# A change to a kernel

A Trainium2 kernel in raw Bass. Each change is traced through the code before it is run; then its result is given, and at the end why.

## The inputs

The reference program's inputs, by name, type and shape:

~~~text
L0_attn_x: float32 [8, 256, 128]
L0_attn_Wq: float32 [128, 128]
L0_attn_bq: float32 [128]
L0_attn_Wk: float32 [128, 128]
L0_attn_bk: float32 [128]
L0_attn_Wv: float32 [128, 128]
L0_attn_bv: float32 [128]
L0_attn_Wo: float32 [128, 128]
L0_attn_bo: float32 [128]
L0_ffn_gate_w: float32 [16, 128]
L0_ffn_w1: float32 [16, 128, 512]
L0_ffn_w2: float32 [16, 512, 128]
L1_attn_Wq: float32 [128, 128]
L1_attn_bq: float32 [128]
L1_attn_Wk: float32 [128, 128]
L1_attn_bk: float32 [128]
L1_attn_Wv: float32 [128, 128]
L1_attn_bv: float32 [128]
L1_attn_Wo: float32 [128, 128]
L1_attn_bo: float32 [128]
L1_ffn_W1: float32 [128, 512]
L1_ffn_b1: float32 [512]
L1_ffn_W2: float32 [512, 128]
L1_ffn_b2: float32 [128]
~~~

## The kernel

This version passes the check below. Parts that the changes do not touch are left out, as marked.

~~~python
from contextlib import ExitStack
import concourse.bass as bass
from concourse import mybir
F32 = mybir.dt.float32
BF16 = mybir.dt.bfloat16
U32 = mybir.dt.uint32
ALU = mybir.AluOpType
ACT = mybir.ActivationFunctionType
AX_X = mybir.AxisListType.X
P = 128
BATCH, SEQ, DM = 8, 256, 128
HEADS = 16
HD = DM // HEADS
HV = HD + 1
TILES = BATCH * SEQ // P
TOKENS = TILES * P
CH = 4
CHUNKS = TILES // CH
CT = CH * P
KT = SEQ // P
GROUPS = 4
JH = HEADS // GROUPS
ITERS = BATCH * GROUPS
VW = JH * HV
TOPU = 27
ROUNDS = 4
MASKED = 1024.0
SCALE = HD ** -0.5
EPS = 1e-5
NEG = -3.0e38
EXPERTS, HID = 16, 512
HC = HID // P
CAP = 160
CAPH = CAP // 2
SLOTS = EXPERTS * CAP
RING = 8
XB = 4
ER = TILES * EXPERTS
PARTS = 3
STACK = PARTS * PARTS * HD
def build(nc, x, w0, bqk0, bv0, bo0, gate, w1, w2, w5, bqk1, bv1, bo1, ffw1, ffb1, ffw2, ffb2,
          ident_d, neg_ident_d, hmask_d, cos_d, sin_d, triu_d, rev_d, spill_d, out):
    with ExitStack() as ctx:
        def sb(name, shape, dt=F32):
            return ctx.enter_context(nc.sbuf_tensor(name, shape, dt))
        def sem(name):
            return ctx.enter_context(nc.semaphore(name))
        def pair(name):
            return [sem(f"{name}0"), sem(f"{name}1")]
        dispatched = nc.dram_tensor("dispatched", (SLOTS + TOKENS, DM), F32, kind="Internal").ap()
        parts_d = nc.dram_tensor("parts_d", (BATCH, 2, PARTS, HD, HEADS * SEQ), BF16, kind="Internal").ap()
        expert_out = nc.dram_tensor("expert_out", (SLOTS, DM), F32, kind="Internal").ap()
# ... lines 53 to 84 left out
        qk_all = sb("qk_all", [P, 2, TOKENS])
        q_st = sb("q_st", [P, JH, SEQ])
        v_all = sb("v_all", [P, TILES, GROUPS, VW])
        v_st = sb("v_st", [P, KT, JH, 32])
        ot_sb = sb("ot_sb", [P, SEQ])
        top = sb("top", [P, 2, 4, 8 * ROUNDS])
        peak = sb("peak", [P, 2, 4])
        rest = sb("rest", [P, 4, SEQ])
        mask = sb("mask", [P, 2, 4, SEQ])
        k_st = sb("k_st", [P, JH, SEQ])
        neg_ident = sb("neg_ident", [P, P])
        row_max = sb("row_max", [P, 4, 2])
        negm = sb("negm", [P, 2, 4])
        s_sb = sb("s_sb", [P, 2, 4, SEQ])
        e_sb = sb("e_sb", [P, 2, 4, SEQ])
        pt_sb = sb("pt_sb", [P, 2, 2, KT, SEQ])
        recip = sb("recip", [P, KT, JH])
        hT = sb("hT", [P, 2, HC, CT])
        parts = [hT[:, s].rearrange("p c n -> p (c n)").bitcast(BF16).rearrange("p (a i n) -> p a i n", i=2, n=CT) for s in range(2)]
        left = s_sb[:, 0].rearrange("p u n -> p (u n)").rearrange("p (i n) -> p i n", i=2)
        q_parts = q_st[:, 0:JH // 2, :].rearrange("p j n -> p (j n)").bitcast(BF16).rearrange("p (j n) -> p j n", j=JH)
        logits = sb("logits", [P, TILES, EXPERTS])
        rt = sb("rt", [P, 4, TILES, EXPERTS])
# ... lines 108 to 115 left out
        ps = ctx.enter_context(nc.psum_tensor("ps", [P, 8, 512], F32))
# ... lines 117 to 132 left out
        k_staged = sem("k_staged")
        top_step = sem("top_step")
        peak_done, tops_done, mask_go = sem("peak_done"), sem("tops_done"), sem("mask_go")
        masked = sem("masked")
        max_done = sem("max_done")
        neg_done = pair("neg_done")
        exp_done = pair("exp_done")
        scores_saved = sem("scores_saved")
        probs_T = pair("probs_T")
        pt_done = pair("pt_done")
        pt_done_v = sem("pt_done_v")
# ... lines 144 to 169 left out
        stored = sem("stored")
        block = ctx.enter_context(nc.Block())
        ps_q, ps_k, ps_v, ps_qr, ps_kr = (ps[:, i, :] for i in range(2, 7))
        ps_down = ps[:, 3, :]
        def ps_T(m):
            return ps[:, m % 2, :]
        def ps_qkv0(c):
            own, other = c % 2, 1 - c % 2
            return [ps[:, i, :] for i in ((2, 3, 4) if c == 0 else (other, own, other))]
        def ps_out(L):
            return ps[:, 2 if L else 1, :]
        ps_logits = ps[:, 0, 0:CH * EXPERTS]
        ps_scores0 = ps[:, 2:4, :].rearrange("p a (b n) -> p (a b) n", b=KT)
        def ps_scores(hp):
            return ps[:, 2 * hp:2 * hp + 2, :].rearrange("p a (b n) -> p (a b) n", b=KT)
        ps_o = ps[:, 6, 0:SEQ]
        ps_ctx = ps[:, 7, 0:SEQ]
        def staggered(a, b):
            order = [(a, 0), (a, 1)] + [e for c in range(2, CHUNKS) for e in ((a, c), (b, c - 2))]
            return order + [(b, CHUNKS - 2), (b, CHUNKS - 1)]
        IN0 = [("qkv0", c) for c in range(CHUNKS)]
        OUT0 = [e for c in range(CHUNKS) for e in (("out0", c), ("gates", c))]
        IN1 = [("qkv1", c) for c in range(CHUNKS)]
        OUT1 = staggered("out1", "mlp")
        AT = {e: m for m, e in enumerate(IN0 + OUT0 + IN1 + OUT1)}
        LEAD = 3
        OUT_LAG = 3
        OUT_AT = [(c + 1) * ITERS // CHUNKS - 1 + OUT_LAG for c in range(CHUNKS - 1)]
        LOOPS = list(zip([LEAD] + [i + 2 for i in OUT_AT], OUT_AT + [ITERS]))
        NORMS = {"qkv0": 0, "gates": 1, "qkv1": 2, "mlp": 3}
        @block.sync
        def _(sp):
            rows = x.rearrange("b (t p) d -> p (b t) d", p=P)
            for c in range(CHUNKS):
                sp.dma_start(x_sb[:, c * CH:(c + 1) * CH, :], rows[:, c * CH:(c + 1) * CH, :]).then_inc(x_in[c], 16)
            for dst, src in ((ident[:], ident_d), (neg_ident[:], neg_ident_d), (hmask[:], hmask_d), (wqkvo[0][:], w0), (bqk[0][:], bqk0),
                             (bv_b[0][:], bv0.partition_broadcast(P)), (bo_b[0][:], bo0.partition_broadcast(P))):
                sp.dma_start(dst, src).then_inc(consts_in, 16)
            for dst, src in ((wqkvo[1][:], w5), (bqk[1][:], bqk1), (bv_b[1][:], bv1.partition_broadcast(P)),
                             (bo_b[1][:], bo1.partition_broadcast(P)), (cos_t[:], cos_d), (sin_t[:], sin_d)):
                sp.dma_start(dst, src).then_inc(late_in, 16)
            for dst, src in ((gate_sb[:], gate), (triu[:], triu_d), (rev[:], rev_d), (spill[:], spill_d)):
                sp.dma_start(dst, src).then_inc(route_in, 16)
            for dst, src in ((ffw1_sb[:], ffw1), (ffw2_sb[:], ffw2.rearrange("(c p) d -> p c d", p=P)),
                             (ffb1_sb[:], ffb1), (ffb2_b[:], ffb2.partition_broadcast(P))):
                sp.dma_start(dst, src).then_inc(ff_in, 16)
            for r in range(RING):
                sp.dma_start(w1_ring[:, r], w1[r]).then_inc(w_in[r], 16)
                sp.dma_start(w2_ring[:, r], w2[r].rearrange("(c p) d -> p c d", p=P)).then_inc(w_in[r], 16)
            sp.wait_ge(setup_dve, 2)
            sp.dma_start(dispatched[0:SLOTS, :].rearrange("(a p) d -> p a d", p=P), zero_rows[:].unsqueeze(1).to_broadcast([P, SLOTS // P, DM])).then_inc(zeroed, 16)
            sp.wait_ge(scattered, 16 * TILES)
            def load_rows(i, s):
                e0 = i * RING + s * XB
                sp.dma_start(xg[:, s], dispatched[bass.ds(e0 * CAP, XB * CAP), :].rearrange("(a p) d -> p a d", p=CAPH))\
                    .then_inc(xg_in[s], 16)
            def store_rows(i, r):
                e = i * RING + r
                sp.wait_ge(y_saved, i * RING + r + 1)
                sp.dma_start(expert_out[bass.ds(e * CAP, CAP), :].rearrange("(a p) d -> p a d", p=CAPH), y_sb[:, r])\
                    .then_inc(y_out, 16)
# ... lines 231 to 239 left out
            for c in range(CHUNKS):
                sp.wait_ge(part_made, PARTS * (c + 1))
                for b in (2 * c, 2 * c + 1):
# ... lines 243 to 247 left out
                    if b >= 2:
                        sp.wait_ge(scores_done[1], 2 * GROUPS * (b - 1))
                    if b:
                        sp.wait_ge(stack_in, 16 * 4 * b)
# ... lines 252 to 262 left out
            sp.wait_ge(stored, 16 * CHUNKS)
        @block.gpsimd
        def _(pool):
            nc.gpsimd.memset(neg_half[:], -0.5).then_inc(setup_done, 1)
            nc.gpsimd.memset(v_st[:], 0.0).then_inc(setup_done, 1)
            nc.gpsimd.memset(v_all[:], 1.0).then_inc(setup_done, 1)
            def rstd(n, c):
                pool.wait_ge(ln_step, (CH + 1) * (n * CHUNKS + c + 1))
                if n == 0 and c == 0:
                    pool.wait_ge(setup_done, 1)
                cs = slice(c * CH, (c + 1) * CH)
                nc.gpsimd.tensor_tensor(ln_rstd[:, cs], ln_ve[:, cs], neg_half[:, cs], ALU.pow).then_inc(rstd_done, 1)
            def add_bias(n, c, bias):
                pool.wait_ge(normed, CH * (n * CHUNKS + c + 1))
                xs = x_sb[:, c * CH:(c + 1) * CH, :]
                nc.gpsimd.tensor_tensor(xs, xs, bias[:].unsqueeze(1).to_broadcast([P, CH, DM]), ALU.add).then_inc(bias_added, 1)
            def spread(dst, i, it, hp):
                b, g = it // GROUPS, it % GROUPS
                src = qk_all[:, i, bass.ds(b * SEQ, SEQ)].unsqueeze(1).to_broadcast([P, 2, SEQ])
                m = hmask[:, bass.ds(g * JH + 2 * hp, 2)].unsqueeze(2).to_broadcast([P, 2, SEQ])
                return nc.gpsimd.tensor_tensor(dst[:, 2 * hp:2 * hp + 2, :], src, m, ALU.mult)
            def stage_q(it, hp):
                if it is not first:
                    pool.wait_ge(scores_done[0], 2 * it + hp - 1)
                spread(q_st, 0, it, hp).then_inc(q_staged[0], 1)
            def stack_row(it):
                return it // GROUPS % 2 * (2 * HEADS) + it % GROUPS * JH
            def stage_stacked(it, hp):
                if hp == 0:
                    pool.wait_ge(stack_in, 16 * 4 * (it // GROUPS + 1))
                if it is not first:
                    pool.wait_ge(scores_done[1], 2 * it + hp - 1)
                nc.gpsimd.tensor_copy(q_parts[:, 2 * hp:2 * hp + 2, :], stack[:, bass.ds(stack_row(it) + 2 * hp, 2), :])\
                    .then_inc(q_staged[1], 1)
            def leave(c, a):
                pool.wait_ge(part_made, PARTS * c + a + 1)
                whole = qk_all[:, :, c * CT:(c + 1) * CT] if a == 0 else left
                nc.gpsimd.tensor_tensor(left, whole, parts[c % 2][:, a], ALU.subtract).then_inc(left_made, 1)
            def stage_k(it, hp):
                if it is not first:
                    pool.wait_ge(probs_T[0], 2 * (2 * it + hp - 1))
                spread(k_st, 1, it, hp).then_inc(k_staged, 1)
            def masks(it, hp):
                n = 2 * it + hp
                pool.wait_ge(peak_done, n + 1)
                if it is not first:
                    pool.wait_ge(probs_T[0], 2 * (n - 1))
                pool.wait_ge(tops_done, 4 * n + 4)
                pool.sem_inc(mask_go, 1)
                for u in range(4):
                    nc.gpsimd.tensor_scalar(mask[:, hp, u, :], s_sb[:, hp, u, :], top[:, hp, u, TOPU - 1:TOPU], peak[:, hp, u:u + 1],
                                            ALU.is_lt, ALU.add).then_inc(masked, 1)
            def stage_v(L, it):
                b, g = it // GROUPS, it % GROUPS
                if it is not first:
                    pool.wait_ge(pv_done[L], 2 * it)
                nc.gpsimd.tensor_copy(
                    v_st[:, :, :, 0:HV],
                    v_all[:, bass.ds(b * KT, KT), bass.ds(g, 1), :].rearrange("p t a (j d) -> p t (a j) d", d=HV),
                ).then_inc(v_staged[L], 1)
            first = 0
            def serve0():
                pool.wait_ge(q_saved[0], 1)
                pool.wait_ge(k_saved[0], 1)
                pool.wait_ge(v_saved[0], CH)
                pool.wait_ge(setup_done, 3)
                def half(it, hp, values, following):
                    if following is not None:
                        stage_q(following, hp)
                    stage_k(it, hp)
                    if values is not None and hp == 0:
                        stage_v(0, values)
                    masks(it, hp)
                def step(it):
                    half(it, 0, it - 1, it + 1)
                    half(it, 1, it - 1, it + 1)
                stage_q(first, 0)
                stage_q(first, 1)
                for it in range(LEAD):
                    for hp in range(2):
                        n = 2 * it + hp
                        half(it, hp, it - 1 if it else None, it + 1)
                        if n + 2 < CHUNKS:
                            rstd(0, n + 2)
                        if n < CHUNKS:
                            add_bias(0, n, bo_b[0])
                pool.wait_ge(q_saved[0], CHUNKS)
                pool.wait_ge(k_saved[0], CHUNKS)
                pool.wait_ge(v_saved[0], TILES)
                for c, (start, end) in enumerate(LOOPS):
                    with pool.Fori(start, min(end, ITERS - 1)) as it:
                        step(it)
                    if c < len(OUT_AT):
                        step(end)
                        rstd(1, c)
                        step(end + 1)
                half(ITERS - 1, 0, ITERS - 2, None)
                half(ITERS - 1, 1, ITERS - 2, None)
                stage_v(0, ITERS - 1)
            def serve1():
                pool.wait_ge(q_saved[1], CHUNKS)
                pool.wait_ge(v_saved[1], TILES)
                def step(it, values):
                    stage_stacked(it, 0)
                    stage_stacked(it, 1)
                    if values is not None:
                        stage_v(1, values)
                step(first, None)
                step(1, first)
                done = 2
                for c in range(1, CHUNKS):
                    for a in range(PARTS):
                        step(done + a, done + a - 1)
                        if a:
                            leave(c, a - 1)
                    end = ITERS if c == CHUNKS - 1 else c * ITERS // CHUNKS
                    with pool.Fori(done + PARTS, end) as it:
                        step(it, it - 1)
                    done = end
                stage_v(1, ITERS - 1)
            rstd(0, 0)
            rstd(0, 1)
            pool.wait_ge(consts_in, 16 * 7)
            serve0()
            rstd(1, CHUNKS - 1)
            pool.wait_ge(zeroed, 16)
            pool.wait_ge(slots_ready, 2)
            for t in range(TILES):
                pool.indirect_dma_start(dispatched[:, :], bass.IndirectOffsetOnAxis(slot_idx[:, t:t + 1], 0),
                                        xn_all[:, t, :], None).then_inc(scattered, 16)
            for r in range(RING):
                pool.wait_ge(ey_done, r + 1)
# ... lines 395 to 398 left out
            for t in range(TILES):
                pool.indirect_dma_start(xn_all[:, t, :], None, expert_out[:, :],
                                        bass.IndirectOffsetOnAxis(back_idx[:, t:t + 1], 0)).then_inc(gathered[t // CH], 16)
            for c in range(CHUNKS):
# ... lines 403 to 417 left out
        def _(act):
            def save_rowsT(use, c):
                m = AT[use, c]
                act.wait_ge(rows_T, m + 1)
                nc.scalar.activation(rowsT[:, m % 2, :], ps_T(m), ACT.Copy).then_inc(rowsT_saved, 1)
            def save_q(c):
                act.wait_ge(proj_done[0], 3 * c + 1)
                nc.scalar.activation(qk_all[:, 0, c * CT:(c + 1) * CT], ps_qkv0(c)[0], ACT.Identity, bias=bqk[0][:, 0:1]).then_inc(q_saved[0], 1)
            def save_rope_q(c):
                if c:
                    act.wait_ge(q_saved[1], c)
                for i, p in enumerate((ps_q, ps_qr)):
                    act.wait_ge(proj_done[1], 5 * c + 1 + i)
                    nc.scalar.activation(rope_t[:, i, 0, :], p, ACT.Identity, bias=bqk[1][:, 2 * i:2 * i + 1]).then_inc(rope_q, 1)
            def part(c, a):
                if a == 0:
                    act.wait_ge(q_saved[1], c + 1)
                    act.wait_ge(k_saved[1], c + 1)
                    if c >= 2:
                        act.wait_ge(parts_out, 16 * 4 * PARTS * (c - 1))
                else:
                    act.wait_ge(left_made, (PARTS - 1) * c + a)
                whole = qk_all[:, :, c * CT:(c + 1) * CT] if a == 0 else left
                nc.scalar.activation(parts[c % 2][:, a], whole, ACT.Copy).then_inc(part_made, 1)
            def save_logits(c):
                act.wait_ge(logits_done, c + 1)
                nc.scalar.activation(logits[:, c * CH:(c + 1) * CH, :], ps_logits.rearrange("p (t e) -> p t e", e=EXPERTS),
                                     ACT.Copy).then_inc(logits_saved, 1)
            def save_hidden(c):
                for i in range(2):
                    act.wait_ge(h_done, HC * c + i + 1)
                    nc.scalar.activation(hT[:, c % 2, i, :], ps[:, 4 + i, :], ACT.Relu, bias=ffb1_sb[:, i:i + 1]).then_inc(h_saved_a, 1)
            after = {"qkv0": save_q, "gates": save_logits, "qkv1": save_rope_q, "mlp": save_hidden}
            def walk(entries):
                save_rowsT(*entries[0])
                for e, following in zip(entries, entries[1:] + [None]):
                    if following:
                        save_rowsT(*following)
                    if e[0] in after:
                        after[e[0]](e[1])
                    if e == ("qkv1", 1):
                        for a in range(PARTS):
                            part(0, a)
            def exps(L, it, hp):
                n = 2 * it + hp
                act.wait_ge(neg_done[L], n + 1)
                if it is not first:
                    act.wait_ge(probs_T[L], 2 * (2 * it + hp - 2) + 2)
                src = ps_scores(hp)
                for u in range(4):
                    nc.scalar.activation(e_sb[:, hp, u, :], src[:, u, :], ACT.Exp,
                                         bias=negm[:, hp, u:u + 1], scale=SCALE).then_inc(exp_done[L], 1)
            def save_scores(it, hp):
                act.wait_ge(scores_done[0], 2 * it + hp + 1)
                if it is not first:
                    act.wait_ge(masked, 4 * (2 * it + hp - 1))
                nc.scalar.activation(s_sb[:, hp], ps_scores0, ACT.Copy).then_inc(scores_saved, 1)
            def top_exps(it, hp):
                n = 2 * it + hp
                for jj in range(2):
                    act.wait_ge(probs_T[0], 2 * n + jj + 1)
                    if it is not first:
                        act.wait_ge(pv_done[0], n - 1)
                    nc.scalar.activation(pt_sb[:, hp, jj].rearrange("p a n -> p (a n)"), ps[:, 4 + jj, :], ACT.Exp, scale=SCALE)\
                        .then_inc(pt_done[0], 1)
            def attention0():
                def first_half(it):
                    save_scores(it, 0)
                    if it is not first:
                        top_exps(it - 1, 0)
                    if it is not first and it is not second:
                        save_ot(0, it - 2)
                def second_half(it):
                    save_scores(it, 1)
                    if it is not first:
                        top_exps(it - 1, 1)
                second = 1
                for n in range(2 * LEAD):
                    (second_half if n % 2 else first_half)(n // 2)
                    if 1 <= n - 1 < CHUNKS:
                        save_rowsT("qkv0", n - 1)
                        save_q(n - 1)
                for c, (start, end) in enumerate(LOOPS):
                    with act.Fori(start, end) as it:
                        first_half(it)
                        second_half(it)
                    if c < len(OUT_AT):
                        first_half(end)
                        second_half(end)
                        save_rowsT("out0", c)
                        first_half(end + 1)
                        second_half(end + 1)
                        save_rowsT("gates", c)
                        save_logits(c)
# ... lines 512 to 515 left out
            def save_pt(it, hp):
                n = 2 * it + hp
                act.wait_ge(probs_T[1], 2 * n + 1)
                if it is not first:
                    act.wait_ge(pv_done[1], n - 1)
                nc.scalar.activation(pt_sb[:, hp, 0].rearrange("p a n -> p (a n)"), ps[:, 4, :], ACT.Copy).then_inc(pt_done[1], 1)
            def save_ot(L, it):
                act.wait_ge(pv_done[L], 2 * it + 2)
                if it is not first:
                    act.wait_ge(ctx_T[L], it)
                nc.scalar.activation(ot_sb[:], ps_o, ACT.Copy).then_inc(ot_saved[L], 1)
            first = 0
            def attention1():
                def step(it, prev, before_prev):
                    if before_prev is not None:
                        save_ot(1, before_prev)
                    exps(1, it, 0)
                    if prev is not None:
                        save_pt(prev, 1)
                    exps(1, it, 1)
                    save_pt(it, 0)
                step(first, None, None)
                step(1, first, None)
                done = 2
                for c in range(1, CHUNKS):
                    for a in range(PARTS):
                        step(done + a, done + a - 1, done + a - 2)
                        part(c, a)
                    end = ITERS if c == CHUNKS - 1 else c * ITERS // CHUNKS
                    with act.Fori(done + PARTS, end) as it:
                        step(it, it - 1, it - 2)
                    done = end
                save_ot(1, ITERS - 2)
                save_pt(ITERS - 1, 1)
# ... lines 550 to 559 left out
            def save_y(e):
                act.wait_ge(ey_done, e + 1)
                if e >= RING:
                    act.wait_ge(y_out, 16 * (e - RING + 1))
                nc.scalar.activation(y_sb[:, e % RING].rearrange("p a d -> p (a d)"),
                                     ps[0:CAPH, 6 + e % 2, 0:2 * DM], ACT.Copy).then_inc(y_saved, 1)
# ... lines 566 to 580 left out
        def _(pe):
            first = 0
            def turn_rows(use, c):
                m = AT[use, c]
                if use in NORMS:
                    pe.wait_ge(normed, CH * (NORMS[use] * CHUNKS + c + 1))
                if m >= 2:
                    pe.wait_ge(rowsT_saved, m - 1)
                for t in range(CH):
                    mm = nc.tensor.transpose(ps_T(m)[:, t * P:(t + 1) * P], xn_all[:, c * CH + t, :], ident[:])
                mm.then_inc(rows_T, 1)
            def qkv(L, c, rT, tile):
                w = wqkvo[L]
                if L and c:
                    pe.wait_ge(q_saved[1], c)
                    pe.wait_ge(k_saved[1], c)
# ... lines 597 to 609 left out
            def project(L, c, tile):
                if L and c:
                    pe.wait_ge(res_done[1], c)
                for t in range(CH):
                    mm = nc.tensor.matmul(ps_out(L)[:, t * P:(t + 1) * P], tile(t), wqkvo[L][:, 3, :], start=True, stop=True)
                mm.then_inc(out_done[L], 1)
            def gates(c, tile):
                for t in range(CH):
                    mm = nc.tensor.matmul(ps_logits[:, t * EXPERTS:(t + 1) * EXPERTS], tile(t), gate_sb[:], start=True, stop=True)
                mm.then_inc(logits_done, 1)
            def beside(use, c):
                if use == "qkv0":
                    pe.wait_ge(k_saved[0], c)
                    pe.wait_ge(v_saved[0], CH * c)
                elif use == "out0":
                    if c:
                        pe.wait_ge(logits_saved, c)
                    pe.wait_ge(ctx_done[0], (c + 1) * ITERS // CHUNKS)
                elif use == "gates":
                    pe.wait_ge(res_done[0], c + 1)
                turn_rows(use, c)
                product(use, c)
            def mlp(c, rT):
                for i in range(HC):
                    if c:
                        pe.wait_ge(h_saved_a if i < 2 else h_saved_v, 2 * c)
                    nc.tensor.matmul(ps[:, 4 + i, :], ffw1_sb[:, i * P:(i + 1) * P], rT, start=True, stop=True).then_inc(h_done, 1)
                if c:
                    mlp_down(c - 1)
                if c == CHUNKS - 1:
                    mlp_down(c)
            def mlp_down(c):
                pe.wait_ge(h_saved_a, 2 * c + 2)
                pe.wait_ge(h_saved_v, 2 * c + 2)
                if c:
                    pe.wait_ge(added, c)
                for t in range(CH):
                    for i in range(HC):
                        mm = nc.tensor.matmul(ps_down[:, t * P:(t + 1) * P], hT[:, c % 2, i, t * P:(t + 1) * P], ffw2_sb[:, i, :],
                                              start=(i == 0), stop=(i == HC - 1))
                mm.then_inc(ff_done, 1)
# ... lines 651 to 654 left out
                def tile(t):
                    return rT[:, t * P:(t + 1) * P]
# ... lines 657 to 664 left out
            def walk(entries):
                turn_rows(*entries[0])
                for e, following in zip(entries, entries[1:] + [None]):
                    if following:
                        turn_rows(*following)
                    product(*e)
            def scores(L, it, hp):
# ... lines 672 to 681 left out
                for jj in range(2):
                    if L == 0:
                        q, k = q_st, qk_all[:, 1, bass.ds(b * SEQ, SEQ)]
                    else:
                        q = q_parts
                        k = stack[:, bass.ds(b % 2 * (2 * HEADS) + HEADS + it % GROUPS * JH + 2 * hp + jj, 1), :].rearrange("p a n -> p (a n)")
                    for qt in range(KT):
                        mm = nc.tensor.matmul(dst[:, 2 * jj + qt, :], q[:, 2 * hp + jj, qt * P:(qt + 1) * P], k, start=True, stop=True)
                mm.then_inc(scores_done[L], 1)
            def masked_scores(it, hp):
                n = 2 * it + hp
                b = it // GROUPS
                pe.wait_ge(k_staged, n + 1)
                for jj in range(2):
                    if not (it is first and hp == 0):
                        pe.wait_ge(pt_done[0], 2 * n + jj - 1)
                    pe.wait_ge(masked, 4 * n + 2 * jj + 2)
                    for kt in range(KT):
                        out = ps[:, 4 + jj, kt * SEQ:(kt + 1) * SEQ]
                        nc.tensor.matmul(out, k_st[:, 2 * hp + jj, kt * P:(kt + 1) * P], qk_all[:, 0, bass.ds(b * SEQ, SEQ)],
                                         start=True, stop=False, skip_group_check=True)
                        for qt in range(KT):
                            mm = nc.tensor.matmul(out[:, qt * P:(qt + 1) * P], mask[:, hp, 2 * jj + qt, kt * P:(kt + 1) * P], neg_ident[:],
                                                  start=False, stop=(qt == KT - 1), skip_group_check=True)
                    mm.then_inc(probs_T[0], 1)
            def turn(L, it, hp):
                n = 2 * it + hp
                for jj in range(2):
                    pe.wait_ge(exp_done[L], 4 * n + 2 * jj + 2)
                    if not (it is first and hp == 0):
                        pe.wait_ge(pt_done_v if jj else pt_done[1], n)
                    for kt in range(KT):
                        for qt in range(KT):
                            mm = nc.tensor.transpose(ps[:, 4 + jj, kt * SEQ + qt * P:kt * SEQ + (qt + 1) * P],
                                                     e_sb[:, hp, 2 * jj + qt, kt * P:(kt + 1) * P], ident[:])
                    mm.then_inc(probs_T[L], 1)
            def sum_values(L, it, hp):
                n = 2 * it + hp
# ... lines 720 to 725 left out
                else:
                    pe.wait_ge(pt_done[1], n + 1)
                    pe.wait_ge(pt_done_v, n + 1)
                for kt in range(KT):
                    for jj in range(2):
                        j = 2 * hp + jj
                        mm = nc.tensor.matmul(ps_o[32 * j:32 * j + 32, :], v_st[:, kt, j, :], pt_sb[:, hp, jj, kt, :],
                                              start=(kt == 0), stop=(kt == KT - 1), skip_group_check=True)
                mm.then_inc(pv_done[L], 1)
            def turn_back(L, it):
                pe.wait_ge(ot_saved[L], it + 1)
                if it is not first:
                    pe.wait_ge(ctx_done[L], it)
                for qt in range(KT):
                    mm = nc.tensor.transpose(ps_ctx[:, qt * P:(qt + 1) * P], ot_sb[:, qt * P:(qt + 1) * P], ident[:])
                mm.then_inc(ctx_T[L], 1)
            def attention0():
                def first_half(it):
                    scores(0, it, 0)
                    masked_scores(it - 1, 0)
                    if it is not second:
                        sum_values(0, it - 2, 1)
                def second_half(it):
                    scores(0, it, 1)
                    masked_scores(it - 1, 1)
                    sum_values(0, it - 1, 0)
                    if it is not second:
                        turn_back(0, it - 2)
# ... lines 754 to 765 left out
                pe.wait_ge(route_in, 16 * 4)
                for c, (start, end) in enumerate(LOOPS):
                    with pe.Fori(start, end) as it:
                        first_half(it)
                        second_half(it)
                    if c < len(OUT_AT):
                        first_half(end)
                        second_half(end)
                        beside("out0", c)
                        first_half(end + 1)
                        second_half(end + 1)
                        beside("gates", c)
                masked_scores(ITERS - 1, 0)
# ... lines 779 to 786 left out
                def first_step(it):
                    scores(1, it, 1)
                    turn(1, it - 1, 1)
                    if it is not second:
                        turn_back(1, it - 2)
                    sum_values(1, it - 1, 0)
                def second_step(it):
                    if it is not last:
                        scores(1, it + 1, 0)
                    if it is not first:
                        sum_values(1, it - 1, 1)
                    turn(1, it, 0)
# ... lines 799 to 830 left out
            def expert_rows(e):
                s = (e // XB) % 2
                pe.wait_ge(xg_in[s], 16 * (e // RING + 1))
                if e >= 2:
                    pe.wait_ge(xeT_done, e - 1)
                for a in range(2):
                    mm = nc.tensor.transpose(ps[:, e % 2, a * CAPH:(a + 1) * CAPH], xg[:, s, 2 * (e % XB) + a, :], ident[0:CAPH, 0:CAPH])
                mm.then_inc(xe_T, 1)
            def expert_up(e):
                r = e % RING
                pe.wait_ge(w_in[r] if e < RING else w_again[r], 32)
                pe.wait_ge(xeT_done, e + 1)
                if e >= 2:
                    pe.wait_ge(relu_done, 2 * (e - 2) + 2)
                for bank in range(2):
                    for i in range(2):
                        c = 2 * bank + i
                        mm = nc.tensor.matmul(ps[:, 2 + 2 * (e % 2) + bank, i * CAP:(i + 1) * CAP],
                                              w1_ring[:, r, c * P:(c + 1) * P], xeT[:, e % 2, :], start=True, stop=True)
                    mm.then_inc(eh_done, 1)
            def expert_down(e):
                pe.wait_ge(relu_done, 2 * e + 2)
                if e >= 2:
                    pe.wait_ge(y_saved, e - 1)
                for a in range(2):
                    for c in range(HC):
                        mm = nc.tensor.matmul(ps[0:CAPH, 6 + e % 2, a * DM:(a + 1) * DM], ehT[:, e % 2, c, a * CAPH:(a + 1) * CAPH],
                                              w2_ring[:, e % RING, c, :], start=(c == 0), stop=(c == HC - 1))
                mm.then_inc(ey_done, 1)
# ... lines 860 to 881 left out
        def _(dve):
            first = 0
            def row_stats(n, c):
                for t in range(c * CH, (c + 1) * CH):
                    last = nc.vector.bn_stats(stats[:, t, :], x_sb[:, t, :])
                last.then_inc(stats_done, 1)
                dve.wait_ge(stats_done, n * CHUNKS + c + 1)
                for t in range(c * CH, (c + 1) * CH):
                    nc.vector.bn_aggr(ln_mv[:, t, :], stats[:, t, :]).then_inc(ln_step, 1)
                dve.wait_ge(ln_step, (CH + 1) * (n * CHUNKS + c) + CH)
                cs = slice(c * CH, (c + 1) * CH)
                nc.vector.tensor_scalar(ln_ve[:, cs], ln_mv[:, cs, 1], EPS, None, ALU.add).then_inc(ln_step, 1)
            def normalize(n, c):
                dve.wait_ge(rstd_done, n * CHUNKS + c + 1)
                for t in range(c * CH, (c + 1) * CH):
                    nc.vector.tensor_scalar(xn_all[:, t, :], x_sb[:, t, :], ln_mv[:, t, 0:1], ln_rstd[:, t:t + 1],
                                            ALU.subtract, ALU.mult).then_inc(normed, 1)
            def save_v(L, c, count):
                dve.wait_ge(proj_done[L], count)
                v = ps_v if L else ps_qkv0(c)[2]
                for t in range(CH):
                    dst = v_all[:, c * CH + t].rearrange("p g (j d) -> p g j d", d=HV)[:, :, :, 0:HD]
                    nc.vector.tensor_tensor(dst, v[:, t * P:(t + 1) * P].rearrange("p (g j d) -> p g j d", g=GROUPS, j=JH),
                                            bv_b[L][:].rearrange("p (g j d) -> p g j d", g=GROUPS, j=JH), ALU.add).then_inc(v_saved[L], 1)
            def save_kv0(c):
                dve.wait_ge(proj_done[0], 3 * c + 2)
                nc.vector.tensor_scalar(qk_all[:, 1, c * CT:(c + 1) * CT], ps_qkv0(c)[1], bqk[0][:, 1:2], None, ALU.add).then_inc(k_saved[0], 1)
                save_v(0, c, 3 * c + 3)
            def save_qkv1(c):
                for i, p in enumerate((ps_k, ps_kr)):
                    dve.wait_ge(proj_done[1], 5 * c + 3 + i)
                    nc.vector.tensor_scalar(rope_t[:, i, 1, :], p, bqk[1][:, 2 * i + 1:2 * i + 2], None, ALU.add).then_inc(rope_step, 1)
                save_v(1, c, 5 * c + 5)
                dve.wait_ge(rope_q, 2 * c + 2)
                dve.wait_ge(rope_step, 6 * c + 2)
                for i, f in enumerate((cos_t, sin_t)):
                    nc.vector.tensor_tensor(rope_t[:, i], rope_t[:, i], f[:].unsqueeze(1).to_broadcast([P, 2, CT]), ALU.mult).then_inc(rope_step, 2)
                dve.wait_ge(rope_step, 6 * c + 6)
                nc.vector.tensor_tensor(qk_all[:, 1, c * CT:(c + 1) * CT], rope_t[:, 0, 1, :], rope_t[:, 1, 1, :], ALU.add).then_inc(k_saved[1], 1)
                nc.vector.tensor_tensor(qk_all[:, 0, c * CT:(c + 1) * CT], rope_t[:, 0, 0, :], rope_t[:, 1, 0, :], ALU.add).then_inc(q_saved[1], 1)
            def top_half(it, hp):
                n = 2 * it + hp
                dve.wait_ge(scores_saved, n + 1)
                if it is not first:
                    dve.wait_ge(masked, 4 * (n - 1))
                dve.sem_inc(top_step, 1)
                k = 1
                for r in range(ROUNDS):
                    src = rest if r else s_sb[:, hp]
                    last = r == ROUNDS - 1
                    for u in range(4):
                        if r:
                            dve.wait_ge(top_step, k - 3 + u * last)
                        nc.vector.max(top[:, hp, u, 8 * r:8 * r + 8], src[:, u, :]).then_inc(tops_done if last else top_step, 1)
                        k += not last
                    if r == 0:
                        dve.wait_ge(top_step, k)
                        nc.vector.tensor_scalar(peak[:, hp], top[:, hp, :, 0], 1 / MASKED, None, ALU.mult).then_inc(peak_done, 1)
                    if not last:
                        for u in range(4):
                            dve.wait_ge(top_step, k - 3)
                            nc.vector.match_replace(rest[:, u, :], top[:, hp, u, 8 * r:8 * r + 8], src[:, u, :], NEG).then_inc(top_step, 1)
                            k += 1
                dve.wait_ge(top_step, k)
                dve.sem_clear(top_step)
            def max_half(it, hp):
                s = ps_scores(hp)
                dve.wait_ge(scores_done[1], 2 * it + hp + 1)
                nc.vector.tensor_reduce(row_max[:, :, hp], s, AX_X, ALU.max).then_inc(max_done, 1)
                dve.wait_ge(max_done, 2 * it + hp + 1)
                nc.vector.tensor_scalar(negm[:, hp, :], row_max[:, :, hp], -SCALE, None, ALU.mult).then_inc(neg_done[1], 1)
            def contexts(L, it):
                b, g = it // GROUPS, it % GROUPS
                dve.wait_ge(ctx_T[L], it + 1)
                v = ps_ctx.rearrange("p (q j d) -> p q j d", q=KT, j=JH)
                nc.vector.reciprocal(recip[:], v[:, :, :, HD]).then_inc(recip_done[L], 1)
                dve.wait_ge(recip_done[L], it + 1)
                dst = xn_all[:, bass.ds(b * KT, KT), bass.ds(g * JH * HD, JH * HD)].rearrange("p q (j d) -> p q j d", d=HD)
                nc.vector.tensor_tensor(dst, v[:, :, :, 0:HD], recip[:].unsqueeze(3).to_broadcast([P, KT, JH, HD]), ALU.mult)\
                    .then_inc(ctx_done[L], 1)
            def attention0():
                for n in range(2 * LEAD):
                    top_half(n // 2, n % 2)
                    if 1 <= n - 1 < CHUNKS:
                        save_kv0(n - 1)
                    if 1 <= n < CHUNKS:
                        normalize(0, n)
                    if n + 2 < CHUNKS:
                        dve.wait_ge(x_in[n + 2], 16)
                        row_stats(0, n + 2)
                def step(it):
                    top_half(it, 0)
                    contexts(0, it - OUT_LAG)
                    top_half(it, 1)
                for c, (start, end) in enumerate(LOOPS):
                    with dve.Fori(start, end) as it:
                        step(it)
                    if c < len(OUT_AT):
                        step(end)
                        add_attention(0, c)
                        top_half(end + 1, 0)
                        contexts(0, end + 1 - OUT_LAG)
                        normalize(1, c)
                        top_half(end + 1, 1)
                for it in range(ITERS - OUT_LAG, ITERS):
                    contexts(0, it)
            def save_pt(it, hp):
                n = 2 * it + hp
                dve.wait_ge(probs_T[1], 2 * n + 2)
                if it is not first:
                    dve.wait_ge(pv_done[1], n - 1)
                nc.vector.tensor_copy(pt_sb[:, hp, 1].rearrange("p a n -> p (a n)"), ps[:, 5, :]).then_inc(pt_done_v, 1)
            def attention1():
                max_half(first, 0)
                max_half(first, 1)
                max_half(1, 0)
                save_pt(first, 0)
                max_half(1, 1)
                save_pt(first, 1)
                with dve.Fori(2, ITERS) as it:
                    max_half(it, 0)
                    save_pt(it - 1, 0)
                    max_half(it, 1)
                    save_pt(it - 1, 1)
                    contexts(1, it - 2)
                save_pt(ITERS - 1, 0)
                save_pt(ITERS - 1, 1)
                contexts(1, ITERS - 2)
                contexts(1, ITERS - 1)
            def add_attention(L, c):
                dve.wait_ge(bias_added, (L * CHUNKS) + c + 1)
                dve.wait_ge(out_done[L], c + 1)
                xs = x_sb[:, c * CH:(c + 1) * CH, :]
                nc.vector.tensor_tensor(xs, xs, ps_out(L).rearrange("p (t d) -> p t d", d=DM), ALU.add).then_inc(res_done[L], 1)
                dve.wait_ge(res_done[L], c + 1)
                row_stats(2 * L + 1, c)
            nc.vector.memset(ones_b[:], 1.0).then_inc(setup_dve, 1)
            nc.vector.memset(zero_rows[:], 0.0).then_inc(setup_dve, 1)
            dve.wait_ge(x_in[0], 16)
            row_stats(0, 0)
            normalize(0, 0)
            dve.wait_ge(consts_in, 16 * 7)
            dve.wait_ge(x_in[1], 16)
            row_stats(0, 1)
            save_kv0(0)
            attention0()
            dve.wait_ge(route_in, 16 * 4)
            nc.vector.tensor_copy(triu_b[:], triu[:]).then_inc(setup_dve, 1)
            add_attention(0, CHUNKS - 1)
            normalize(1, CHUNKS - 1)
            steps = [0]
            def step(ins):
                ins.then_inc(rstep, 1)
                steps[0] += 1
                dve.wait_ge(rstep, steps[0])
            def col(a):
                return a.unsqueeze(2).to_broadcast([P, TILES, EXPERTS])
            lmax, who, esum, prob, place, keep, slot, tmp, weight = (rs[:, i, :] for i in range(9))
            dve.wait_ge(logits_saved, CHUNKS)
            step(nc.vector.tensor_reduce(lmax, logits[:], AX_X, ALU.max))
            step(nc.vector.tensor_tensor(rt[:, 0], logits[:], col(lmax), ALU.subtract))
            step(nc.vector.tensor_scalar(rt[:, 2], rt[:, 0], 0.0, None, ALU.is_ge))
            step(nc.vector.tensor_tensor(rt[:, 2], rt[:, 2], rev[:], ALU.mult))
            step(nc.vector.tensor_reduce(who, rt[:, 2], AX_X, ALU.max))
            step(nc.vector.tensor_tensor(rt[:, 3], rt[:, 2], col(who), ALU.is_equal))
            nc.vector.tensor_copy(mask_b[:], rt[:, 3]).then_inc(mask_done, 1)
            dve.wait_ge(gate_exp, 1)
            step(nc.vector.tensor_reduce(esum, rt[:, 1], AX_X, ALU.add))
            step(nc.vector.reciprocal(prob, esum))
            dve.wait_ge(cum_done, 1)
            step(nc.vector.tensor_tensor(rt[:, 0], rt[:, 3], ps[:, 6, 0:ER].rearrange("p (t e) -> p t e", e=EXPERTS), ALU.mult))
            step(nc.vector.tensor_reduce(place, rt[:, 0], AX_X, ALU.add))
            step(nc.vector.tensor_scalar(keep, place, float(CAP), None, ALU.is_le))
            step(nc.vector.tensor_scalar(tmp, who, -float(CAP), float(EXPERTS * CAP - 1), ALU.mult, ALU.add))
            step(nc.vector.tensor_tensor(slot, tmp, place, ALU.add))
            step(nc.vector.tensor_tensor(tmp, slot, spill[:], ALU.subtract))
            step(nc.vector.tensor_tensor(tmp, tmp, keep, ALU.mult))
            nc.vector.tensor_tensor(slot_idx[:], tmp, spill[:], ALU.add).then_inc(slots_ready, 1)
            nc.vector.tensor_tensor(back_idx[:], slot, keep, ALU.mult).then_inc(slots_ready, 1)
            step(nc.vector.tensor_tensor(weight, prob, keep, ALU.mult))
            for e in range(EXPERTS):
                for bank in range(2):
# ... lines 1064 to 1066 left out
                    nc.vector.tensor_scalar(ehT[:, e % 2, 2 * bank:2 * bank + 2, :].rearrange("p c n -> p (c n)"),
                                            ps[:, 2 + 2 * (e % 2) + bank, 0:2 * CAP], 0.0, None, ALU.max).then_inc(relu_done, 1)
            dve.wait_ge(ey_done, EXPERTS)
            nc.vector.memset(ring[STACK // 32 * 32:P], 0.0).then_inc(stack_zeroed, 1)
            def add_moe(c):
                dve.wait_ge(gathered[c], 16 * CH)
                for t in range(c * CH, (c + 1) * CH):
                    nc.vector.scalar_tensor_tensor(out=x_sb[:, t, :], in0=xn_all[:, t, :], scalar=weight[:, t:t + 1], in1=x_sb[:, t, :],
                                                   op0=ALU.mult, op1=ALU.add).then_inc(moe_added, 1)
                dve.wait_ge(moe_added, CH * (c + 1))
                row_stats(2, c)
# ... lines 1078 to 1088 left out
            def save_hidden(c):
                for i in range(2, HC):
                    dve.wait_ge(h_done, HC * c + i + 1)
                    nc.vector.tensor_scalar(hT[:, c % 2, i, :], ps[:, 4 + i, :], ffb1_sb[:, i:i + 1], 0.0, ALU.add, ALU.max).then_inc(h_saved_v, 1)
            def add_mlp(c):
                dve.wait_ge(bias_added, 2 * CHUNKS + c + 1)
                dve.wait_ge(ff_done, c + 1)
                xs = x_sb[:, c * CH:(c + 1) * CH, :]
                nc.vector.tensor_tensor(xs, xs, ps_down.rearrange("p (t d) -> p t d", d=DM), ALU.add).then_inc(added, 1)
            for c in range(CHUNKS + 3):
                if c < CHUNKS:
# ... lines 1100 to 1106 left out
def kernel(**inputs):
# ... lines 1108 to 1113 left out
    def columns(*rows):
        return np.ascontiguousarray(np.stack(rows, axis=1))
    d = np.arange(DM) % HD
    inv_freq = (f32(1.0) / f32(10000.0) ** (np.arange(0, HD, 2, dtype=f32) / f32(HD))).astype(f32)
    angle = (inv_freq[d % (HD // 2)][:, None] * np.tile(np.arange(SEQ, dtype=f32), CT // SEQ)[None, :]).astype(f32)
    sign = np.where(d % 2 == 0, f32(-1), f32(1))[:, None]
    token = np.arange(TILES, dtype=f32)[None, :] * P + np.arange(P, dtype=f32)[:, None]
    arrays = {
        "x": a["L0_attn_x"],
# ... lines 1123 to 1137 left out
        "ident_d": np.eye(P, dtype=f32),
        "neg_ident_d": np.eye(P, dtype=f32) * f32(-MASKED),
        "hmask_d": (np.arange(DM)[:, None] // HD == np.arange(HEADS)[None, :]).astype(f32),
        "cos_d": np.cos(angle).astype(f32),
        "sin_d": (sign * np.sin(angle)).astype(f32),
# ... lines 1143 to 1148 left out
    args = {k: nc.dram_tensor(f"in_{k}", v.shape, F32, kind="ExternalInput").ap() for k, v in arrays.items()}
    out = nc.dram_tensor("out_0", (BATCH, SEQ, DM), F32, kind="ExternalOutput").ap()
# ... lines 1151 to 1154 left out
~~~

## The check

Each version is built for the chip and then run in the instruction-level simulator with its race detector on. The run must end, and the outputs must be finite and agree with the reference within bounds. A version can fail by a data race, a semaphore race, a deadlock, NaN or inf, wrong values, a read of memory that it has not written, or a refusal by the build. The simulator fills memory that was never written with NaN and refuses most reads of bytes that still belong to an earlier tile. The race detector takes semaphore waits and drains, with what follows from them, as order. Queue order serves between TensorE's matmuls and transposes, except in the row-tile case below; on another engine it does not order a compute instruction's write after an earlier compute instruction's read, whatever the distance. It also counts as data races, when nothing orders them, two engines on one PSUM bank and 32-partition quadrant, reads included; two matmuls from different row tiles of one tiling mode into one bank and quadrant; and two Pool instructions in which different Q7 cores both read or both write the same 16 partitions, the cores being counted from each operand's start partition. A wait on an engine's compute instruction covers its earlier compute instructions. Most reads of SBUF or PSUM bytes last written under another tensor's name are refused, padding included.

## Change 1, to the kernel above

~~~diff
--- before.py
+++ after.py
@@ -197,6 +197,9 @@
         OUT_AT = [(c + 1) * ITERS // CHUNKS - 1 + OUT_LAG for c in range(CHUNKS - 1)]
         LOOPS = list(zip([LEAD] + [i + 2 for i in OUT_AT], OUT_AT + [ITERS]))
         NORMS = {"qkv0": 0, "gates": 1, "qkv1": 2, "mlp": 3}
+        def mask_unit(engine, hp, u):
+            engine.tensor_scalar(mask[:, hp, u, :], s_sb[:, hp, u, :], top[:, hp, u, TOPU - 1:TOPU], peak[:, hp, u:u + 1],
+                                 ALU.is_lt, ALU.add).then_inc(masked, 1)
         @block.sync
         def _(sp):
             rows = x.rearrange("b (t p) d -> p (b t) d", p=P)
@@ -310,8 +313,7 @@
                 pool.wait_ge(tops_done, 4 * n + 4)
                 pool.sem_inc(mask_go, 1)
                 for u in range(4):
-                    nc.gpsimd.tensor_scalar(mask[:, hp, u, :], s_sb[:, hp, u, :], top[:, hp, u, TOPU - 1:TOPU], peak[:, hp, u:u + 1],
-                                            ALU.is_lt, ALU.add).then_inc(masked, 1)
+                    mask_unit(nc.gpsimd, hp, u)
             def stage_v(L, it):
                 b, g = it // GROUPS, it % GROUPS
                 if it is not first:
@@ -357,7 +359,7 @@
                         rstd(1, c)
                         step(end + 1)
                 half(ITERS - 1, 0, ITERS - 2, None)
-                half(ITERS - 1, 1, ITERS - 2, None)
+                stage_k(ITERS - 1, 1)
                 stage_v(0, ITERS - 1)
             def serve1():
                 pool.wait_ge(q_saved[1], CHUNKS)
@@ -919,7 +921,7 @@
                 dve.wait_ge(rope_step, 6 * c + 6)
                 nc.vector.tensor_tensor(qk_all[:, 1, c * CT:(c + 1) * CT], rope_t[:, 0, 1, :], rope_t[:, 1, 1, :], ALU.add).then_inc(k_saved[1], 1)
                 nc.vector.tensor_tensor(qk_all[:, 0, c * CT:(c + 1) * CT], rope_t[:, 0, 0, :], rope_t[:, 1, 0, :], ALU.add).then_inc(q_saved[1], 1)
-            def top_half(it, hp):
+            def top_half(it, hp, done=None):
                 n = 2 * it + hp
                 dve.wait_ge(scores_saved, n + 1)
                 if it is not first:
@@ -934,11 +936,13 @@
                             dve.wait_ge(top_step, k - 3 + u * last)
                         nc.vector.max(top[:, hp, u, 8 * r:8 * r + 8], src[:, u, :]).then_inc(tops_done if last else top_step, 1)
                         k += not last
-                    if r == 0:
-                        dve.wait_ge(top_step, k)
-                        nc.vector.tensor_scalar(peak[:, hp], top[:, hp, :, 0], 1 / MASKED, None, ALU.mult).then_inc(peak_done, 1)
+                    if r == 1 and done is not None:
+                        contexts(0, done)
                     if not last:
                         for u in range(4):
+                            if r == 0 and u == 2:
+                                dve.wait_ge(top_step, k - 2)
+                                nc.vector.tensor_scalar(peak[:, hp], top[:, hp, :, 0], 1 / MASKED, None, ALU.mult).then_inc(peak_done, 1)
                             dve.wait_ge(top_step, k - 3)
                             nc.vector.match_replace(rest[:, u, :], top[:, hp, u, 8 * r:8 * r + 8], src[:, u, :], NEG).then_inc(top_step, 1)
                             k += 1
@@ -950,11 +954,13 @@
                 nc.vector.tensor_reduce(row_max[:, :, hp], s, AX_X, ALU.max).then_inc(max_done, 1)
                 dve.wait_ge(max_done, 2 * it + hp + 1)
                 nc.vector.tensor_scalar(negm[:, hp, :], row_max[:, :, hp], -SCALE, None, ALU.mult).then_inc(neg_done[1], 1)
-            def contexts(L, it):
-                b, g = it // GROUPS, it % GROUPS
+            def reciprocals(L, it):
                 dve.wait_ge(ctx_T[L], it + 1)
                 v = ps_ctx.rearrange("p (q j d) -> p q j d", q=KT, j=JH)
                 nc.vector.reciprocal(recip[:], v[:, :, :, HD]).then_inc(recip_done[L], 1)
+            def contexts(L, it):
+                b, g = it // GROUPS, it % GROUPS
+                v = ps_ctx.rearrange("p (q j d) -> p q j d", q=KT, j=JH)
                 dve.wait_ge(recip_done[L], it + 1)
                 dst = xn_all[:, bass.ds(b * KT, KT), bass.ds(g * JH * HD, JH * HD)].rearrange("p q (j d) -> p q j d", d=HD)
                 nc.vector.tensor_tensor(dst, v[:, :, :, 0:HD], recip[:].unsqueeze(3).to_broadcast([P, KT, JH, HD]), ALU.mult)\
@@ -971,8 +977,8 @@
                         row_stats(0, n + 2)
                 def step(it):
                     top_half(it, 0)
-                    contexts(0, it - OUT_LAG)
-                    top_half(it, 1)
+                    reciprocals(0, it - OUT_LAG)
+                    top_half(it, 1, it - OUT_LAG)
                 for c, (start, end) in enumerate(LOOPS):
                     with dve.Fori(start, end) as it:
                         step(it)
@@ -980,10 +986,15 @@
                         step(end)
                         add_attention(0, c)
                         top_half(end + 1, 0)
-                        contexts(0, end + 1 - OUT_LAG)
+                        reciprocals(0, end + 1 - OUT_LAG)
                         normalize(1, c)
-                        top_half(end + 1, 1)
+                        top_half(end + 1, 1, end + 1 - OUT_LAG)
+                dve.wait_ge(tops_done, 4 * 2 * ITERS)
+                dve.wait_ge(masked, 4 * (2 * ITERS - 1))
+                for u in range(4):
+                    mask_unit(nc.vector, 1, u)
                 for it in range(ITERS - OUT_LAG, ITERS):
+                    reciprocals(0, it)
                     contexts(0, it)
             def save_pt(it, hp):
                 n = 2 * it + hp
@@ -1003,11 +1014,13 @@
                     save_pt(it - 1, 0)
                     max_half(it, 1)
                     save_pt(it - 1, 1)
+                    reciprocals(1, it - 2)
                     contexts(1, it - 2)
                 save_pt(ITERS - 1, 0)
                 save_pt(ITERS - 1, 1)
-                contexts(1, ITERS - 2)
-                contexts(1, ITERS - 1)
+                for it in (ITERS - 2, ITERS - 1):
+                    reciprocals(1, it)
+                    contexts(1, it)
             def add_attention(L, c):
                 dve.wait_ge(bias_added, (L * CHUNKS) + c + 1)
                 dve.wait_ge(out_done[L], c + 1)
~~~

### Trace

1. Diff by hunk.
   - `mask_unit(engine, hp, u)`: new helper. It writes `mask[:, hp, u]`, reads `s_sb`, `top` and `peak`, and increments `masked`.
   - Pool `masks`: now calls the helper.
   - `serve0` tail: `half(ITERS - 1, 1, ITERS - 2, None)` becomes `stage_k(ITERS - 1, 1)`.
   - `top_half`: gains `done`; the `peak` op moves between the second and third `match_replace` of round 0; `contexts(0, done)` runs in round 1.
   - `contexts`: split into `reciprocals` (`ctx_T`, `recip`, bank 7) and `contexts` (`recip_done`, `ctx_done`, `xn_all`).
   - `attention0` on Vector: callers changed; a tail issues four `mask_unit(nc.vector, 1, u)` after waits on `tops_done` and `masked`.
   - `attention1` on Vector: calls both parts in sequence.

2. Constants: ITERS = 8 * 4 = 32, CHUNKS = 4, so OUT_AT = [10, 18, 26] and LOOPS = (3,10), (12,18), (20,26), (28,32). Halves are numbered n = 2*it+hp, from 0 to 63.

3. Is the moved `peak` still fed by complete `top` values? `sem_inc` puts `top_step` at 1, and four maxes take it to 5 with k = 5. Replace u=0 waits for 2 and leaves k = 6; u=1 waits for 3 and leaves k = 7. At u=2 the wait is `k - 2` = 5, which is the fourth max. Replaces 0 and 1 add 6 and 7, issued after the maxes on a strict-FIFO engine, so 5 names the fourth max. Later, u=2 waits for 4 and u=3 for 5. Round 1 starts at k = 9 and waits for 6, 7, 8, 9, the four replaces. The counts agree. The overwrite of `peak[:, hp]` follows `wait_ge(masked, 4 * (n - 1))`, which covers masks n-2, the last reader of that half.

4. Does `contexts` inside round 1 disturb `top_step`? It increments only `ctx_done`. After it, replace u=0 waits for 13 - 3 = 10, the first max of round 1. Nothing is disturbed, and the final wait and clear see the same k.

5. Can the later `ctx_done` deadlock? For a middle trip it = 15, PE `second_half(15)` runs scores(15,1), masked_scores(14,1), sum_values(14,0), then turn_back(13), which waits for `ctx_done[0]` >= 13, i.e. contexts(12).
   - Vector does contexts(12) in top_half(15,1), after `scores_saved` >= 32. ACT gets that from scores(15,1), issued before turn_back(13).
   - ACT's save_ot(13) needs `pv_done` 28, from `first_half(15)`, and `ctx_T` 13, from turn_back(12) in trip 14.
   - masks(14,1) needs `probs_T` >= 56, through half 27, which ran in trip 14. No cycle closes.

6. Chunk boundary, end = 10: `beside("out0", 0)` waits for `ctx_done` >= 8, i.e. contexts(7), now in top_half(10,1). That half needs scores_saved 22, already produced from PE's `second_half(10)`. Then top_half(11,0), reciprocals(8), normalize(1,0), top_half(11,1,8). `rstd(1,0)` comes after Pool step(10), and its statistics need only `out0`. contexts(8) writes tiles 4 and 5, while normalize writes tiles 0 to 3. Both sides progress.

7. Is `recip` overwritten while the previous `contexts` still reads it? `reciprocals(it)` waits for `ctx_T` >= it+1; PE raises that only after `pe.wait_ge(ctx_done[L], it)`. So the previous multiply has completed, through PE. The same wait keeps PE off bank 7 during both Vector reads. This holds in both layers.

8. Last half, count of `masked`: Pool ends at half(31,0), n = 62, giving 4 * 63 = 252. Vector waits for `4 * (2 * ITERS - 1)` = 252 and adds four. PE for n = 63 waits for 254 and 256. The increments are ordered by that wait. `stage_k(31,1)` keeps k_staged at 64. `half` with hp=1 had no `stage_v` and no following stage_q, so only `masks(31,1)` went away. `mask_go` loses an increment; no printed line waits on it, and whether an omitted one does is not visible.

9. Are the Vector reads in `mask_unit` ordered? `dve.wait_ge(tops_done, 256)` covers the last maxes and, earlier on the engine, `peak`. `s_sb[:, 1]` was written before scores_saved 64. The operands are fp32 SBUF tensors and [P,1] scalars, legal on Vector.

10. Waits removed with `masks(31,1)`: `peak_done` 64, `probs_T[0]` >= 2 * (63 - 1) = 124, `tops_done` 256. Only the last has a direct replacement. The 124 guarded the write: `mask[:, 1]` was last read by masked_scores(30,1), n = 61, whose matmuls take `mask[:, hp, 2 * jj + qt, ...]` and raise `probs_T` to 123 and 124. Does another path deliver that order to Vector?
    - `masked` 252: masks(31,0), n = 62, waited for `probs_T` >= 122, halves through 60. `stage_k(31,0)` also waited for 122. `stage_v(0,30)` waited for `pv_done` 60, the end of sum_values(29,1) in PE `first_half(31)`. None reaches n = 61.
    - Pool's `stage_k(31,1)` waits for 124, but stands after masks(31,0), so its wait is not carried by `masked` 252.
    - `scores_saved` 64: ACT needs scores_done 64. PE `second_half(31)` issues `scores(0, it, 1)` first and `masked_scores(it - 1, 1)` second, so scores(31,1) precedes the read in question. ACT's earlier top_exps(30,0) waited for `probs_T` 2 * 60 + 2 = 122.
    - `ctx_T` 29 for reciprocals(28) comes from turn_back(28) in `second_half(30)`, again earlier.
    - `tops_done` is Vector's own; its chain is the items above.

    No wait therefore puts the n = 61 matmul reads before Vector's writes of `mask[:, 1, u]`. The omitted lines of `scores` cannot help, since work inside scores(31,1) precedes the reads on PE, and the omitted PE tail comes later still.

11. Does step 10 need an unlucky schedule? The race detector judges by order, not by time. Vector's four selection rounds probably outlast those matmuls, so values would likely be right, yet the pair remains unordered. The old code ordered exactly this pair with `pool.wait_ge(probs_T[0], 2 * (n - 1))`.

12. Remaining places: Vector `attention1` calls the two parts in the old order, with unchanged waits. Pool's `tensor_copy` into `v_st` for it = 31 keeps its `pv_done` 62 wait.

13. Weighing: the moved `peak`, the split contexts and the counts hold. The write of `mask[:, 1]` by Vector against PE's read in masked_scores(30,1) has no ordering wait on any schedule. A deadlock from `mask_go` would need an unseen waiter. The forecast is a data race on `mask`.

Verdict before the run: it fails with a data race (chance of passing: 4 in 100).

### Result

The version failed with a data race.

~~~text
RaceCondition: Single-core race (core 0)
WRITE(mask) without proper synchronization with prior op READ(mask) which is PE instruction #1376, but this WRITE is only synchronized with PE instructions through #1374.
Prior Instruction I-3682 :  PE Matmult out=[dt.float32@ps_set+2048:[[4096, 128], [1, 128]]] in=[dt.float32@neg_ident_set:[[128, 128], [1, 128]], dt.float32@mask_set+1024:[[2048, 128], [1, 128]]] start_tensor_calc=False stop_tensor_calc=False tile_size=(128, 128) tile_position=(0, 0) 
Current Instruction I-6607 : DVE TensorScalarPtr wait:S[masked]>=252 out=[dt.float32@mask_set+1024:[[2048, 128], [1, 256]]] in=[dt.float32@s_sb_set+1024:[[2048, 128], [1, 256]], dt.float32@top_set+154:[[256, 128], [1, 1]], dt.float32@peak_set+4:[[8, 128], [1, 1]]] op0=AluOpType.is_lt reverse0=False op1=AluOpType.add reverse1=False apply_transpose=False is_tensor_scalar_addr=False is_scalar_tensor_tensor=False is_tensor_tensor_scan=False negate_second_output=False  update:S[masked]++1
~~~

## Trying a fix

Step 10 found it. `mask_set+1024` is `mask[:, 1, 0]`: I-6607 is the first tail `mask_unit(nc.vector, 1, u)`, holding only `masked` 252. I-3682 is a bank-4 read of `masked_scores`, PE #1376 against covered #1374. Vector needs `probs_T[0]` 124, previously Pool's, directly before that write.

~~~diff
--- before.py
+++ after.py
@@ -991,4 +991,5 @@
                         top_half(end + 1, 1, end + 1 - OUT_LAG)
                 dve.wait_ge(tops_done, 4 * 2 * ITERS)
+                dve.wait_ge(probs_T[0], 2 * (2 * ITERS - 2))
                 dve.wait_ge(masked, 4 * (2 * ITERS - 1))
                 for u in range(4):
~~~

`probs_T[0]` 124 is raised by the last matmul of masked_scores(30,1), so both of its query and key tile reads precede all four Vector writes. That half needs only `masked` 248 and stands before turn_back(29), so the new wait closes no cycle; contexts(28) is already issued. PE's later increments are ordered after the counted ones. The remaining risk is an unseen waiter on `mask_go` or a fault in a left-out line; a pass is likely. Chance of passing: 91 in 100.

The patched version passed the check.

The run confirms that the added wait for `probs_T[0]` 124 cures the fault under the check; the patched version was not run on a chip. It keeps the whole change and gives up only that units 0 and 1 could start at 123. The forecast's "needs only `masked` 248" is false: `masked_scores(30, 1)` also waits for `k_staged` 62 and `pt_done[0]` 121 and 122. Its "bank-4 read" is also wrong: I-3682 reads `mask` and writes bank 4. No hunk was tested alone.

## Why change 1 failed

The deciding rule comes from the check's text: only waits and drains, with what follows from them, order two engines. Before the change, `pool.wait_ge(probs_T[0], 2 * (n - 1))` in `masks(31, 1)` kept the write of `mask[:, 1]` behind PE's reads of it. The Trainium skill's architecture overview calls unsynchronised access to the same memory a real hazard. Neither version was run on a chip, so whether the values would come out wrong there is open.

The trace in hindsight. The forecast before the first run was right. Step 10 decided it: it listed the paths into Vector, found none that reached `probs_T` 124, and named both the read and the write.

Step 8's open doubt about an unseen waiter on `mask_go` is settled for the simulator, because the patched version also drops that increment and passes. The same pass bears out the moved `peak` and the split contexts of steps 3 to 7 under the check, though only together. Step 10 touched the omitted lines of `scores`, but its argument from PE order does not rest on guessing them. Step 11's view of likely timing remains an estimate. Step 6 is wrong that the statistics need only `out0`: `add_attention(0, 0)` also waits for `bias_added` 1. Pool raises that in its lead trips, so the conclusion stands.

To carry over. When a write moves to another engine, list every wait that stood before the moved write, and show for each that the new engine has it, reaches it through a chain, or no longer needs it. A counter raised by the earlier trip carries only the waits that stand before that increment, with what follows from them, here 122 where 124 was needed.
